# A change to a kernel

A Trainium2 kernel in raw Bass. Each change is traced through the code before it is run; then its result is given, and at the end why.

## The inputs

The reference program's inputs, by name, type and shape:

~~~text
x: float32 [4, 512, 512]
ctx_2048: float32 [4, 1024, 512]
mask_BxS2_bf1: bool [4, 1024]
L0_attn_wq_comp: float32 [512, 128]
L0_attn_wq_up: float32 [128, 2048]
L0_attn_wk: float32 [512, 128]
L0_attn_wv: float32 [512, 128]
L0_attn_q_norm_w: float32 [128]
L0_attn_k_norm_w: float32 [128]
L0_attn_sink_logit: float32 [16]
L0_attn_out_w1: float32 [4, 512, 512]
L0_attn_out_w2: float32 [2048, 512]
L0_xattn_Wq: float32 [512, 512]
L0_xattn_Wk: float32 [512, 128]
L0_xattn_Wv: float32 [512, 128]
L0_xattn_Wo: float32 [512, 512]
L0_ffn_w_gate: float32 [2048, 512]
L0_ffn_w_up: float32 [2048, 512]
L0_ffn_w_down: float32 [512, 2048]
~~~

## The kernel

This version passes the check below. Parts that the changes do not touch are left out, as marked.

~~~python
import concourse.bass as bass
from concourse import mybir
from contextlib import ExitStack
F32 = mybir.dt.float32
F32R = mybir.dt.float32r
BF16 = mybir.dt.bfloat16
U8 = mybir.dt.uint8
U32 = mybir.dt.uint32
ALU = mybir.AluOpType
ACT = mybir.ActivationFunctionType
AXX = mybir.AxisListType.X
P = 128
B, T, D = 4, 512, 512
DC = D // P
TILES = B * T // P
TPB = T // P
H1 = 16
G1 = 4
GROUPS = H1 // G1
STEPS = TILES * GROUPS
SPB = TPB * GROUPS
ROT = 64
# ... lines 23 to 26 left out
FFN_CHUNKS = 24
MAGIC = 1.5 * 2.0 ** 23
EPS_Q = 1e-5
BIG = 1e30
# ... lines 31 to 39 left out
        def sem(name):
            return stack.enter_context(nc.semaphore("x_" + name))
# ... lines 42 to 61 left out
def decoder_layer(nc, ins, out):
# ... lines 63 to 66 left out
    with ExitStack() as stack:
        shared = stack.enter_context(nc.sbuf_tensor("shared", [P, 9216], F32))
# ... lines 69 to 90 left out
def phase_self_attention(nc, x_rows, x1_rows, wq_comp, wq_up, wk, wv, q_norm_w, k_norm_w, sink,
                         w1t, w2, c_rope, c_window, c_ident, shared, w_mean, ident, ident_bf, rows, x1_stored, ffn_w, ffn_quant, ffn_total, fetch):
    with ExitStack() as stack:
        def sb(name, shape, dt=F32):
            return stack.enter_context(nc.sbuf_tensor("a_" + name, shape, dt))
# ... lines 96 to 98 left out
        def sem(name):
            sems.append(stack.enter_context(nc.semaphore("a_" + name)))
            return sems[-1]
# ... lines 102 to 104 left out
        window = sb("window", [P, 4 * P])
# ... lines 106 to 117 left out
        f_abs = shared[:, 0:4096].rearrange("p (s n) -> p s n", s=4)
        f_raw = shared[:, 4096:6144].rearrange("p (s n) -> p s n", s=2)
        f_quant = shared[:, 6144:8192].bitcast(BF16).rearrange("p (s n) -> p s n", s=4)
        f_part = sb("f_part", [P, FFN_CHUNKS])
# ... lines 122 to 125 left out
        f_clip = sb("f_clip", [P, 1])
        w12_hi = sb("w12_hi", [P, H1, D], F32R)
        w12_lo = sb("w12_lo", [P, H1, D], F32R)
# ... lines 129 to 137 stand in the diff
        mv = sb("mv", [P, 2])
        ln_var = sb("ln_var", [P, 1])
        ln_rstd = sb("ln_rstd", [P, 1])
# ... lines 141 to 147 left out
        k_ss = sb("k_ss", [P, 2])
        k_r = sb("k_r", [P, 1])
        qcT_hi = sb("qcT_hi", [P, 2, P], F32R)
# ... lines 151 to 159 stand in the diff
        qT_hi = sb("qT_hi", [P, 2, G1, P], F32R)
        qT_lo = sb("qT_lo", [P, 2, G1, P], F32R)
        s_max = sb("s_max", [P, 2, G1])
        neg_max = sb("neg_max", [P, 2, G1])
        sink_arg = sb("sink_arg", [P, 2, G1])
        sink_exp = sb("sink_exp", [P, 2, G1])
# ... lines 166 to 173 stand in the diff
        ps_pT = ps("ps_pT")
        ps_qT = ps("ps_qT")
        ps_a = ps("ps_a")
        ps_out = ps("ps_out")
        ps_front = ps("ps_front")
# ... lines 179 to 189 left out
        proj_made, v_ready, qck_ready = (
            sem(n) for n in ("proj_made", "v_ready", "qck_ready"))
# ... lines 192 to 196 left out
            sem(n) for n in ("up_made", "q_ready", "q_sq_ready", "q_ss_ready", "q_eps_ready", "q_r_ready", "neg_r_ready"))
        q_mul_ready, q_rope_ready = sem("q_mul_ready"), sem("q_rope_ready")
        qT_made, qT_hi_ready, qT_lo_ready = sem("qT_made"), sem("qT_hi_ready"), sem("qT_lo_ready")
# ... lines 200 to 206 stand in the diff
        f_raw_in = [sem(f"f_raw_in{j}") for j in range(2)]
        f_stored = [sem(f"f_stored{j}") for j in range(4)]
        f_sum_out, f_all_in = sem("f_sum_out"), sem("f_all_in")
        f_part_ready, f_sum_ready, f_total_ready, f_mean_ready, f_scale_ready = (
            sem(n) for n in ("f_part_ready", "f_sum_ready", "f_total_ready", "f_mean_ready", "f_scale_ready"))
        f_round_ready, f_clip_ready, f_quant_ready = (sem(n) for n in ("f_round_ready", "f_clip_ready", "f_quant_ready"))
        CS = range(-9, STEPS + 3)
        def blocks(t):
            n4 = t % TPB
# ... lines 216 to 221 stand in the diff
            return range(4) if c == -8 else range(2 * (c + 9), 2 * (c + 9) + 2) if -8 < c < -1 else []
        def merge_bank(m):
            return (ps_s[:, 0:2, :].rearrange("p a n -> p (a n)"), ps_s[:, 2:4, :].rearrange("p a n -> p (a n)"), ps_pT[:, :], ps_qT[:, :])[m % 4]
# ... lines 225 to 236 left out
        def raw_part(m):
            at = rows[:, m - 5, :] if m >= 5 else work[:, m * 512:(m + 1) * 512]
# ... lines 239 to 242 left out
        def _(sp):
# ... lines 244 to 266 left out
            def load_abs(k):
                if k == 0:
                    sp.wait_ge(w12_made, H1)
                if k >= 4:
                    sp.wait_ge(f_part_ready, k - 3)
                sp.dma_start(chunk_view(f_abs[:, k % 4, :], k), ffn_source(k)).then_inc(f_abs_in[k % 4], 16)
# ... lines 273 to 287 left out
            for c in range(STEPS + 3):
# ... lines 289 to 298 left out
                if c == 52:
                    for j in range(4):
                        sp.wait_ge(f_stored[j], 16 * (FFN_CHUNKS // 4))
                    sp.wait_ge(f_part_ready, FFN_CHUNKS)
# ... lines 303 to 313 left out
        def _(act):
            act.dma_start(ident[:, :], c_ident).then_inc(const_in, 16)
            act.dma_start(rope[:, :, :, :], c_rope.rearrange("(j p) a c -> p j a c", p=P)).then_inc(const_in, 16)
            act.dma_start(window[:, :], c_window).then_inc(const_in, 16)
# ... lines 318 to 323 left out
            act.activation(ident_r[:, :], ident[:, :], ACT.Copy).then_inc(round_ready, 1)
            act.activation(ident_bf[:, :], ident[:, :], ACT.Copy).then_inc(round_ready, 1)
            act.activation(window_r[:, :], window[:, P:2 * P], ACT.Copy, scale=-1.0).then_inc(round_ready, 1)
            def split_part(m):
                act.wait_ge(part_in[m], 16)
                act.activation(parts[m][1], raw_part(m), ACT.Copy).then_inc(part_hi_ready, 1)
            for c in CS:
                for m in {-7: (0, 1, 2), -4: (3, 4), -3: (5, 6)}.get(c, ()):
                    split_part(m)
                t = tile_of(c, 6)
                if t is not None:
                    act.wait_ge(hT_made, t + 1)
                    act.activation(hT_hi[:, :, :], ps_front[:, :].rearrange("p (a b) -> p a b", a=DC), ACT.Copy)\
                        .then_inc(hT_hi_ready, 1)
                t = tile_of(c, 5)
                if t is not None:
                    act.wait_ge(proj_made, t + 1)
# ... lines 341 to 349 stand in the diff
                if t is not None:
                    act.wait_ge(k_r_ready, t + 1)
                    act.wait_ge(k_w_ready, t + 1)
                    act.activation(qck[:, P:], qck[:, P:], ACT.Copy, scale=k_r[:, :]).then_inc(k_hat_ready, 1)
                t = tile_of(c, 3)
                if t is not None:
                    act.wait_ge(qckT_made, t + 1)
                    act.activation(qcT_hi[:, t % 2, :], ps_front[:, 0:P], ACT.Copy).then_inc(qckT_hi_ready, 1)
                    if t >= 4:
                        act.wait_ge(scores_made, 4 * (t - 2))
                    act.activation(kT_hi[:, t % TPB * P:t % TPB * P + P], ps_front[:, P:2 * P], ACT.Copy).then_inc(qckT_hi_ready, 1)
                for m in merged_heads(c):
                    act.wait_ge(w12_made, m + 1)
                    act.activation(w12_hi[:, m, :], merge_bank(m), ACT.Copy).then_inc(w12_hi_ready, 1)
                if 0 <= c - 24 < FFN_CHUNKS:
# ... lines 365 to 367 left out
                    act.activation(f_raw[:, k % 2, :], f_raw[:, k % 2, :], ACT.Copy, scale=f_scale[:, k // 8:k // 8 + 1], bias=MAGIC)\
                        .then_inc(f_round_ready, 1)
                if 0 <= c - 2 < STEPS:
                    k = c - 2
                    act.wait_ge(a_made, k + 1)
                    act.activation(aT_hi[:, k % 2, :], ps_a[:, :], ACT.Copy).then_inc(aT_hi_ready, 1)
                if 0 <= c + 1 < STEPS:
                    k = c + 1
                    act.wait_ge(qT_made, k + 1)
                    act.activation(qT_hi[:, k % 2], ps_qT[:, :].rearrange("p (a b) -> p a b", a=G1), ACT.Copy).then_inc(qT_hi_ready, 1)
                if 0 <= c < STEPS:
                    act.wait_ge(neg_max_ready, 4 * c + 4)
                    if c >= 2:
                        act.wait_ge(pT_made, c - 1)
                        act.wait_ge(den_ready, c - 1)
                    for j in range(G1):
                        act.activation(p[:, c % 2, j, :], ps_s[:, j, 0:P], ACT.Exp, scale=q_r[:, c % 4, j:j + 1],
# ... lines 385 to 390 stand in the diff
                    if k >= 4:
                        act.wait_ge(f_stored[k % 4], 16 * (k // 4))
                    act.activation(f_quant[:, k % 4, :], f_raw[:, k % 2, :], ACT.Relu, scale=-1.0, bias=f_clip[:, :])\
                        .then_inc(f_clip_ready, 1)
                t = tile_of(c, 8)
                if t is not None:
# ... lines 397 to 401 left out
                if 0 <= c + 3 < STEPS:
# ... lines 403 to 406 left out
                    act.activation(q[:, k % 2], ps_up[:, :].rearrange("p (a b) -> p a b", a=G1), ACT.Copy).then_inc(q_ready, 1)
        @block.vector
        def _(dve):
# ... lines 410 to 412 left out
            dve.tensor_tensor(out=qk_w[:, :], in0=norm_w[:, 0, :], in1=norm_w[:, 1, :], op=ALU.mult).then_inc(const_ready, 1)
            dve.tensor_scalar(neg_sinks[:, :], sinks[:, :], -1.0, None, ALU.mult).then_inc(const_ready, 1)
            dve.wait_ge(const_ready, 4)
            def split_part(m):
                dve.wait_ge(part_hi_ready, m + 1)
                dve.tensor_tensor(out=parts[m][2], in0=raw_part(m), in1=parts[m][1].bitcast(F32), op=ALU.subtract)\
                    .then_inc(part_lo_ready, 1)
            for c in CS:
                t = tile_of(c, 9)
                if t is not None:
# ... lines 423 to 427 left out
                    dve.tensor_scalar(ln_var[:, :], mv[:, 1:2], EPS_LN, None, ALU.add).then_inc(var_ready, 1)
                t = tile_of(c, 8)
                if t is not None:
                    dve.wait_ge(rstd_ready, t + 1)
                    dve.tensor_scalar(ln_bias[:, :], mv[:, 0:1], ln_rstd[:, :], -1.0, ALU.mult, ALU.mult).then_inc(bias_ready, 1)
                for m in {-7: (0, 1, 2), -4: (3, 4), -3: (5, 6)}.get(c, ()):
                    split_part(m)
                if 0 <= c - 25 < FFN_CHUNKS:
                    k = c - 25
                    dve.wait_ge(f_clip_ready, k + 1)
                    dve.tensor_scalar(f_quant[:, k % 4, :], f_quant[:, k % 4, :], 2.0, 1.0, ALU.min, ALU.subtract).then_inc(f_quant_ready, 1)
                t = tile_of(c, 6)
                if t is not None:
                    dve.wait_ge(hT_hi_ready, t + 1)
                    dve.tensor_tensor(out=hT_lo[:, :, :], in0=ps_front[:, :].rearrange("p (a b) -> p a b", a=DC),
                                      in1=hT_hi[:, :, :].bitcast(F32), op=ALU.subtract).then_inc(hT_lo_ready, 1)
                t = tile_of(c, 5)
                if t is not None:
                    dve.wait_ge(k_ss_ready, t + 1)
                    dve.tensor_scalar(k_ss[:, 1:2], k_ss[:, 0:1], 1.0 / P, EPS_RMS, ALU.mult, ALU.add).then_inc(k_eps_ready, 1)
                t = tile_of(c, 3)
                if t is not None:
                    dve.wait_ge(qckT_hi_ready, 2 * t + 2)
                    dve.tensor_tensor(out=qcT_lo[:, t % 2, :], in0=ps_front[:, 0:P], in1=qcT_hi[:, t % 2, :].bitcast(F32),
                                      op=ALU.subtract).then_inc(qckT_lo_ready, 1)
                    cols = slice(t % TPB * P, t % TPB * P + P)
                    dve.tensor_tensor(out=kT_lo[:, cols], in0=ps_front[:, P:2 * P], in1=kT_hi[:, cols].bitcast(F32),
                                      op=ALU.subtract).then_inc(qckT_lo_ready, 1)
                if c % 4 == 2 and 0 <= (c - 6) // 4 < TILES:
# ... lines 457 to 460 left out
                    dve.tensor_tensor(out=x1[:, t % 2, :], in0=ps_out[:, :], in1=xt[:, t % XR1, :], op=ALU.add).then_inc(x1_ready, 1)
                for m in merged_heads(c):
                    dve.wait_ge(w12_hi_ready, m + 1)
                    dve.tensor_tensor(out=w12_lo[:, m, :], in0=merge_bank(m), in1=w12_hi[:, m, :].bitcast(F32), op=ALU.subtract)\
                        .then_inc(w12_lo_ready, 1)
                if 0 <= c < STEPS:
                    g = c % 4
                    dve.wait_ge(scores_made, c + 1)
                    if len(blocks(c // 4)) == 2:
                        dve.copy_predicated(ps_s[:, :, 0:P], own_place, ps_s[:, :, P:2 * P]).then_inc(placed, 1)
                        dve.wait_ge(placed, two_blocks(c + 1))
                    dve.tensor_reduce(out=s_max[:, c % 2, :], in_=ps_s[:, :, 0:P], axis=AXX, op=ALU.max).then_inc(s_max_ready, 1)
                    dve.wait_ge(s_max_ready, c + 1)
                    dve.wait_ge(neg_r_ready, c + 1)
                    for j in range(G1):
                        dve.tensor_scalar(neg_max[:, c % 2, j:j + 1], s_max[:, c % 2, j:j + 1], neg_r[:, c % 4, j:j + 1],
                                          neg_sinks[:, G1 * g + j:G1 * g + j + 1], ALU.mult, ALU.min).then_inc(neg_max_ready, 1)
                if 0 <= c - 2 < STEPS:
                    k = c - 2
                    dve.wait_ge(aT_hi_ready, k + 1)
                    dve.tensor_tensor(out=aT_lo[:, k % 2, :], in0=ps_a[:, :], in1=aT_hi[:, k % 2, :].bitcast(F32), op=ALU.subtract)\
                        .then_inc(aT_lo_ready, 1)
                if 0 <= c + 1 < STEPS:
                    k = c + 1
                    dve.wait_ge(q_r_ready, k + 1)
                    dve.tensor_scalar(neg_r[:, k % 4, :], q_r[:, k % 4, :], -1.0, None, ALU.mult).then_inc(neg_r_ready, 1)
# ... lines 487 to 512 stand in the diff
                        dve.tensor_reduce(out=f_sum[:, m:m + 1], in_=f_part[:, 8 * m:8 * m + 8], axis=AXX, op=ALU.add).then_inc(f_sum_ready, 1)
                    if c in (14, 22, 30):
                        m = c // 8 - 1
                        dve.wait_ge(f_all_in, 16 * (m + 1))
                        dve.tensor_reduce(out=f_total[:, m:m + 1], in_=f_all[:, m, :], axis=AXX, op=ALU.add).then_inc(f_total_ready, 1)
                        dve.wait_ge(f_total_ready, m + 1)
                        dve.tensor_scalar(w_mean[:, m:m + 1], f_total[:, m:m + 1], 1.0 / (D * F), EPS_Q, ALU.mult, ALU.max)\
                            .then_inc(f_mean_ready, 1)
                        dve.wait_ge(f_mean_ready, m + 1)
                        dve.reciprocal(f_scale[:, m:m + 1], w_mean[:, m:m + 1]).then_inc(f_scale_ready, 1)
# ... lines 523 to 528 stand in the diff
            pool.wait_ge(const_in, 96)
            def rotate(x, tmp, n4, heads, mul_ready, count, rope_ready):
                cos = rope[:, n4, 0:2, :].rearrange("p a c -> p (a c)").unsqueeze(1).to_broadcast([P, heads, ROT])
                nsin = rope[:, n4, 2:3, :].to_broadcast([P, heads, 32])
                psin = rope[:, n4, 3:4, :].to_broadcast([P, heads, 32])
                pool.tensor_tensor(out=tmp[:, :, 0, :], in0=x[:, :, 0:ROT], in1=cos, op=ALU.mult).then_inc(mul_ready, 1)
                pool.tensor_tensor(out=tmp[:, :, 1, 0:32], in0=x[:, :, 32:64], in1=nsin, op=ALU.mult).then_inc(mul_ready, 1)
                pool.tensor_tensor(out=tmp[:, :, 1, 32:64], in0=x[:, :, 0:32], in1=psin, op=ALU.mult).then_inc(mul_ready, 1)
                pool.wait_ge(mul_ready, count)
                pool.tensor_tensor(out=x[:, :, 0:ROT], in0=tmp[:, :, 0, :], in1=tmp[:, :, 1, :], op=ALU.add).then_inc(rope_ready, 1)
            for c in CS:
                t = tile_of(c, 9)
                if t is not None:
                    pool.wait_ge(var_ready, t + 1)
                    pool.tensor_tensor(out=ln_rstd[:, :], in0=ln_var[:, :], in1=half_neg[:, 0:1], op=ALU.pow).then_inc(rstd_ready, 1)
                if 0 <= c + 2 < STEPS:
# ... lines 545 to 548 left out
                    pool.tensor_tensor(out=q_sq[:, :, :], in0=q[:, k % 2], in1=q[:, k % 2], op=ALU.mult).then_inc(q_sq_ready, 1)
                    pool.wait_ge(q_sq_ready, k + 1)
                    rotate(q[:, k % 2], q_t, (k // 4) % TPB, G1, q_mul_ready, 3 * k + 3, q_rope_ready)
                t = tile_of(c, 5)
                if t is not None:
                    pool.wait_ge(k_ss_ready, t + 1)
                    rotate(qck[:, P:].unsqueeze(1), k_t[:, :, :].unsqueeze(1), t % TPB, 1, k_mul_ready, 3 * t + 3, k_rope_ready)
# ... lines 556 to 558 left out
                    pool.tensor_tensor(out=qck[:, P:], in0=qck[:, P:], in1=qk_w[:, :], op=ALU.mult).then_inc(k_w_ready, 1)
                if 0 <= c < STEPS:
                    g = c % 4
                    pool.wait_ge(neg_max_ready, 4 * c + 4)
                    pool.tensor_tensor(out=sink_arg[:, c % 2, :], in0=neg_max[:, c % 2, :], in1=sinks[:, G1 * g:G1 * g + G1],
                                       op=ALU.add).then_inc(sink_arg_ready, 1)
                    pool.wait_ge(sink_exp_ready, c + 1)
                    pool.wait_ge(exp_ready, 4 * c + 4)
                    pool.tensor_tensor(out=den[:, c % 2, :], in0=row_sum[:, c % 2, :], in1=sink_exp[:, c % 2, :], op=ALU.add)\
                        .then_inc(den_ready, 1)
                    pool.wait_ge(inv_ready, c + 1)
                    pool.tensor_tensor(out=p[:, c % 2, :, :], in0=p[:, c % 2, :, :],
                                       in1=inv_den[:, c % 2, :].unsqueeze(2).to_broadcast([P, G1, P]), op=ALU.mult).then_inc(p_ready, 1)
                if 0 <= c + 2 < STEPS:
# ... lines 573 to 578 stand in the diff
                pe.matmul(out_ap, hi, rhs_hi, start=start, stop=False)
                pe.matmul(out_ap, hi, rhs_lo, start=False, stop=False)
                return pe.matmul(out_ap, lo, rhs_hi, start=False, stop=stop)
            def front_bank_free(c):
                for s in range(c, c - 5, -1):
                    t = tile_of(s, 7)
                    if t is not None:
                        pe.wait_ge(hT_lo_ready, t + 1)
                        return
                    t = tile_of(s, 6)
                    if t is not None:
                        pe.wait_ge(v_ready, t + 1)
                        pe.wait_ge(qck_ready, t + 1)
                        return
                    t = tile_of(s, 4)
                    if t is not None:
                        pe.wait_ge(qckT_lo_ready, 2 * t + 2)
                        return
            for c in CS:
# ... lines 598 to 616 left out
                if 0 <= c < STEPS:
                    t, g = divmod(c, 4)
                    blk = blocks(t)
                    w = P * len(blk)
                    keys = slice(blk[0] * P, blk[0] * P + w)
# ... lines 622 to 628 left out
                    if len(blk) == 1:
                        for j in range(0, G1, 2):
                            pe.matmul(ps_s[:, j:j + 2, 0:w], ident_r[:, :], window_r[:, :].unsqueeze(1).to_broadcast([P, 2, w]),
                                      start=True, stop=False)
                    for j in range(G1):
                        last = three(ps_s[:, j, 0:w], qT_hi[:, c % 2, j, :], qT_lo[:, c % 2, j, :], kT_hi[:, keys], kT_lo[:, keys],
                                     len(blk) == 2, len(blk) == 2 or j % 2 == 1)
                    last.then_inc(scores_made, 1)
# ... lines 637 to 649 stand in the diff
                    pe.wait_ge(q_rope_ready, k + 1)
                    if k:
                        pe.wait_ge(qT_lo_ready, k)
# ... lines 653 to 655 left out
                        last = pe.transpose(ps_qT[:, j * P:(j + 1) * P], q[:, k % 2, j, :], ident[:, :])
                    last.then_inc(qT_made, 1)
                if 0 <= c - 1 < STEPS:
# ... lines 659 to 667 stand in the diff
                if 0 <= c + 3 < STEPS:
                    k = c + 3
                    t, g = divmod(k, 4)
# ... lines 671 to 677 left out
                    three(ps_up[:, :], qcT_hi[:, t % 2, :], qcT_lo[:, t % 2, :], up_hi[:, cols], up_lo[:, cols], True, True)\
                        .then_inc(up_made, 1)
                t = tile_of(c, 7)
                if t is not None:
                    pe.wait_ge(h_ready, t + 1)
                    front_bank_free(c - 1)
                    for a in range(DC):
                        last = pe.transpose(ps_front[:, a * P:(a + 1) * P], h[:, a * P:(a + 1) * P], ident[:, :])
                    last.then_inc(hT_made, 1)
                t = tile_of(c, 6)
                if t is not None:
# ... lines 689 to 692 left out
                    for a in range(DC):
                        last = three(ps_front[:, 0:3 * P], hT_hi[:, a, :], hT_lo[:, a, :], w_hi[:, a, :], w_lo[:, a, :],
                                     a == 0, a == DC - 1)
                    last.then_inc(proj_made, 1)
                t = tile_of(c, 4)
                if t is not None:
                    pe.wait_ge(k_hat_ready, t + 1)
                    front_bank_free(c - 1)
                    for a in range(2):
                        last = pe.transpose(ps_front[:, a * P:(a + 1) * P], qck[:, a * P:(a + 1) * P], ident[:, :])
                    last.then_inc(qckT_made, 1)
                if 0 <= c - 2 < STEPS:
# ... lines 705 to 709 left out
                    for j in range(G1):
                        hh, cols = G1 * g + j, slice(j * P, (j + 1) * P)
                        last = three(ps_out[:, :], aT_hi[:, k % 2, cols], aT_lo[:, k % 2, cols], w12_hi[:, hh, :], w12_lo[:, hh, :],
# ... lines 713 to 717 left out
S = 1024
KB = S // P
MASKED = 2.0 ** 127
HEADS = B * HX
ROWS = 3 * DH
def phase_cross_attention(nc, x1_rows, x2_rows, ctx_t, mask, wo, c_slopes, c_slope_cols, c_key_rows, c_max_rows, shared, ident, rows, x1_stored,
                          x2_stored, fetch, ffn_quant, ffn_in, ffn_x, ffn_x_in, hq_first, first_max):
    with ExitStack() as stack:
        def sb(name, shape, dt=F32):
            return stack.enter_context(nc.sbuf_tensor("x_" + name, shape, dt))
# ... lines 728 to 730 left out
        def sem(name):
            sems.append(stack.enter_context(nc.semaphore("x_" + name)))
            return sems[-1]
# ... lines 734 to 768 left out
        ps_a = ps("ps_a", (P, 2, 512))
# ... lines 770 to 950 left out
        def _(act):
# ... lines 952 to 967 left out
            def evacuate(name, i, b):
                act.wait_ge(job_made, jobs_until(name, i, b))
                if name == "K":
# ... lines 971 to 973 left out
                    act.activation(k_hi[:, i * 512:(i + 1) * 512], ps_j[:, :], ACT.Copy).then_inc(job_hi_ready, 1)
                if name == "Q":
# ... lines 976 to 979 left out
                    act.activation(q_hi[:, :], ps_j[:, :], ACT.Copy, scale=QSCALE).then_inc(job_hi_ready, 1)
                if name == "V":
                    if b >= 2:
                        act.wait_ge(pv_done, 4 * HX * (b - 1))
                    act.activation(V[:, b % 2, 4 * i:4 * i + 4, :, 0:DH], ps_j[:, :].rearrange("p (t g d) -> p t g d", g=GX, d=DH),
                                   ACT.Copy).then_inc(job_hi_ready, 1)
            def first_k(i):
                act.wait_ge(first_k_made, i + 1)
                act.activation(k_hi[:, i * 512:(i + 1) * 512], ps_b[:, i, :], ACT.Copy).then_inc(first_k_hi_ready, 1)
            def key_rows_of(groups):
                act.activation(K[ROWS:ROWS + 7, groups, :], key_rows[ROWS:ROWS + 7, :].unsqueeze(1).broadcast_to(
                    [7, groups.stop - groups.start, S]), ACT.Copy).then_inc(k_rows_ready, 1)
# ... lines 992 to 1002 left out
            def first_q_hi(i):
                act.wait_ge(first_q_made, i + 1)
                act.activation(q_stage(i, 0)[0], (ps_j[:, :], ps_x[:, :])[i], ACT.Copy, scale=QSCALE).then_inc(first_q_hi_ready, 1)
            act.wait_ge(first_q_made, 1)
            for j in range(2):
                act.activation(Q[0:DH, j, :], ps_j[j * DH:(j + 1) * DH, :], ACT.Copy, scale=QSCALE).then_inc(first_heads_hi_ready, 1)
            for j in range(2):
                act.wait_ge(first_heads_hi_ready, j + 1)
                act.activation(Q[DH:2 * DH, j, :], Q[0:DH, j, :].bitcast(F32), ACT.Copy).then_inc(first_heads_dup_ready, 1)
# ... lines 1012 to 1015 left out
            for c, r in UNITS:
                v, b = 4 * c + r, c // HX
                work = 0 <= c < HEADS
# ... lines 1019 to 1039 left out
                if r == 3 and c >= 1:
# ... lines 1041 to 1044 left out
                    act.activation(pv_lo, ps_o[k % 2][DH:2 * DH, :], ACT.Copy).then_inc(o_copied, 1)
# ... lines 1046 to 1049 left out
                if (c, r) == (HEADS, 0):
                    act.wait_ge(first_max_ready, 3)
                    act.activation(first_row, first_row, ACT.Copy, scale=first_max[:, 2:3], bias=MAGIC).then_inc(first_round_ready, 1)
# ... lines 1053 to 1055 left out
                if work:
# ... lines 1057 to 1061 left out
                    act.activation(p_hi[:, r], p[:, v % 3], ACT.Copy).then_inc(hi_ready, 1)
        @block.vector
        def _(dve):
# ... lines 1065 to 1078 left out
            def first_mask_to_row():
                dve.wait_ge(mask_in, 16)
                for j in range(2):
                    dve.tensor_scalar(mask_row[32 * j:32 * j + 1, :], mask_u8[32 * j:32 * j + 1, j * 512:(j + 1) * 512],
                                       MASKED, MASKED, ALU.mult, ALU.subtract).then_inc(mask_ready, 1)
            def valid(b):
                dve.wait_ge(mask_in, 16 * (b + 1))
                dve.tensor_reduce(out=any_valid[:, b % 2:b % 2 + 1], in_=mask_u8[:, :], axis=AXX, op=ALU.max).then_inc(valid_ready, 1)
            def evacuate(name, i, b):
# ... lines 1088 to 1094 left out
                if name == "Q":
                    dve.wait_ge(job_hi_ready, highs_until[(name, i, b)])
                    dve.scalar_tensor_tensor(out=q_lo[:, :], in0=ps_j[:, :], scalar=QSCALE, in1=q_hi[:, :].bitcast(F32),
                                             op0=ALU.mult, op1=ALU.subtract).then_inc(job_read, 1)
                if name == "V":
                    dve.wait_ge(job_hi_ready, highs_until[(name, i, b)])
                    at = V[:, b % 2, 4 * i:4 * i + 4, :, :]
                    dve.tensor_tensor(out=at[:, :, :, DH:2 * DH],
                                      in0=ps_j[:, :].rearrange("p (t g d) -> p t g d", g=GX, d=DH),
                                      in1=at[:, :, :, 0:DH].bitcast(F32), op=ALU.subtract).then_inc(job_read, 1)
                if name == "out":
                    residual(ps_j, TPB * b + i)
            def residual(bank, k):
                dve.wait_ge(res_in[k % 3], 16 * (k // 3 + 1))
                dve.tensor_tensor(out=x1t[:, k % 3, :], in0=bank[:, :], in1=x1t[:, k % 3, :], op=ALU.add).then_inc(job_read, 1)
            def last_residual(bank, i):
# ... lines 1111 to 1115 left out
                dve.tensor_tensor(out=last_rows(i), in0=bank, in1=last_rows(i), op=ALU.add).then_inc(job_read, 1)
# ... lines 1117 to 1159 left out
            def first_q_lo(i):
                hi, lo = q_stage(i, 0)
                dve.wait_ge(first_q_hi_ready, i + 1)
                dve.scalar_tensor_tensor(out=lo, in0=(ps_j[:, :], ps_x[:, :])[i], scalar=QSCALE, in1=hi.bitcast(F32),
                                         op0=ALU.mult, op1=ALU.subtract).then_inc(first_q_ready, 1)
            dve.wait_ge(first_q_made, 1)
            for j in range(2):
                dve.wait_ge(first_heads_hi_ready, j + 1)
                dve.scalar_tensor_tensor(out=Q[2 * DH:3 * DH, j, :], in0=ps_j[j * DH:(j + 1) * DH, :], scalar=QSCALE,
                                         in1=Q[0:DH, j, :].bitcast(F32), op0=ALU.mult, op1=ALU.subtract).then_inc(first_heads_lo_ready, 1)
            first_q_lo(0)
            for c, r in UNITS:
# ... lines 1172 to 1186 left out
                if r == 2 and 0 <= c + 1 < HEADS:
                    dve.wait_ge(max_made, c + 2)
                    dve.tensor_tensor(out=Q[ROWS:ROWS + 7, (c + 1) % HX, :].rearrange("a (j n) -> a j n", j=TPB),
                                      in0=ps_x[0:7, 0:P].unsqueeze(1).to_broadcast([7, TPB, P]),
                                      in1=max_places.rearrange("a (j n) -> a j n", j=TPB), op=ALU.mult).then_inc(max_row_ready, 1)
# ... lines 1192 to 1204 left out
                if (c, r) == (HEADS - 1, 1):
                    dve.wait_ge(first_rstd_ready, 1)
                    dve.tensor_scalar(ln_bias[:, 0:1], mv[:, 0, 0:1], ln_rstd[:, 0:1], -1.0, ALU.mult, ALU.mult).then_inc(first_bias_ready, 1)
                if (c, r) == (HEADS - 1, 3):
# ... lines 1209 to 1212 left out
                    dve.tensor_scalar(first_max[:, 1:2], first_max[:, 0:1], EPS_Q, 1.0 / QB, ALU.max, ALU.mult).then_inc(first_max_ready, 1)
# ... lines 1214 to 1230 left out
        def _(pool):
            def deviations(b):
                pool.wait_ge(mv_ready, TPB * (b + 1))
                pool.tensor_tensor(out=ln_var[:, :], in0=mv[:, :, 1], in1=eps[:, :], op=ALU.add).then_inc(var_ready, 1)
                pool.wait_ge(var_ready, b + 1)
                pool.tensor_tensor(out=ln_rstd[:, :], in0=ln_var[:, :], in1=half_neg[:, :], op=ALU.pow).then_inc(rstd_ready, 1)
            def normalise(G):
# ... lines 1238 to 1241 left out
                pool.tensor_tensor(out=aT[:, G % (GX + 1), :], in0=num[:, G % 2, :], in1=den[:, G % 2, :], op=ALU.mult).then_inc(aT_ready, 1)
# ... lines 1243 to 1252 left out
            for c, r in UNITS:
                v, b, hh = 4 * c + r, c // HX, c % HX
                if 0 <= c < HEADS:
# ... lines 1256 to 1260 left out
                    pool.tensor_tensor(out=p_lo[:, v % 3], in0=p[:, v % 3], in1=p_hi[:, r].bitcast(F32), op=ALU.subtract).then_inc(lo_ready, 1)
# ... lines 1262 to 1265 left out
                if (c, r) == (HEADS - 1, 0):
                    pool.wait_ge(first_mv_ready, 1)
                    pool.tensor_tensor(out=ln_var[:, 0:1], in0=mv[:, 0, 1:2], in1=eps[:, 0:1], op=ALU.add).then_inc(first_var_ready, 1)
# ... lines 1269 to 1275 left out
            for k in range(TPB):
                cols = slice(k * P, (k + 1) * P)
                pool.wait_ge(inv_ready, 4 * G + k + 1)
                pool.tensor_tensor(out=aT[:, G % (GX + 1), cols], in0=num[:, G % 2, cols], in1=den[:, G % 2, cols], op=ALU.mult).then_inc(aT_ready, 1)
# ... lines 1280 to 1433 left out
def phase_feed_forward(nc, x2_rows, out_rows, c_had, shared, ident, ident_bf, x2_stored, w_mean, ffn_quant, ffn_in, ffn_x, ffn_x_in, hq_first, first_max):
    with ExitStack() as stack:
        def sb(name, shape, dt=F32):
            return stack.enter_context(nc.sbuf_tensor("f_" + name, shape, dt))
# ... lines 1438 to 1440 left out
        def sem(name):
            sems.append(stack.enter_context(nc.semaphore("f_" + name)))
            return sems[-1]
# ... lines 1444 to 1505 left out
        def between_quarters(eng, n, q):
# ... lines 1507 to 1511 left out
            eng.tensor_tensor(out=o[:, :, 0, :], in0=a[:, :, 0, :], in1=a[:, :, 1, :], op=ALU.add).then_inc(fC_ready, 1)
            eng.tensor_tensor(out=o[:, :, 1, :], in0=a[:, :, 0, :], in1=a[:, :, 1, :], op=ALU.subtract).then_inc(fC_ready, 1)
# ... lines 1514 to 1516 left out
            eng.tensor_tensor(out=fA[:, q * 512:(q + 1) * 512], in0=fC[:, 0:512], in1=fC[:, 512:], op=ALU.add).then_inc(fA_ready, 1)
            eng.tensor_tensor(out=fA[:, (q + 1) * 512:(q + 2) * 512], in0=fC[:, 0:512], in1=fC[:, 512:], op=ALU.subtract)\
                .then_inc(fA_ready, 1)
        def between_halves(eng, n, half):
# ... lines 1521 to 1523 left out
            eng.tensor_tensor(out=fB[:, n % 2, half * 1024:(half + 1) * 1024], in0=fA[:, 0:1024], in1=fA[:, 1024:],
                               op=ALU.subtract if half else ALU.add).then_inc(fB_ready, 1)
# ... lines 1526 to 1542 left out
        def _(act):
# ... lines 1544 to 1546 left out
            def quantise(m, half):
                part = zr[:, m % 2, half * 1024:(half + 1) * 1024]
                act.activation(part, part, ACT.Copy, scale=z_max[:, 3:4], bias=MAGIC).then_inc(z_round_ready, 1)
# ... lines 1550 to 1554 left out
            for c in steps:
                i, n = c % 4, c // 4
                if c == 1:
                    act.wait_ge(had_in, 16)
                    act.activation(had[:, :, :], had_raw[:, :, :], ACT.Copy).then_inc(had_ready, 1)
# ... lines 1560 to 1565 left out
                if i == 1 and quarter(c, 13):
# ... lines 1567 to 1570 left out
                    act.activation(zqT[:, 0], ps_q[:, :, :], ACT.Copy, bias=1.0 - QB).then_inc(zqT_ready, 1)
# ... lines 1572 to 1585 left out
                if i == 2 and 1 <= n + 1 < TILES:
# ... lines 1587 to 1589 left out
                    act.activation(hr[:, :], h[:, :], ACT.Copy, scale=h_max[:, 2:3], bias=MAGIC).then_inc(hr_ready, 1)
# ... lines 1591 to 1596 left out
                if quarter(c, 7):
# ... lines 1598 to 1601 left out
                    act.activation(zr[:, m % 2, j * 512:(j + 1) * 512], ps_z[c % 2][:, :], ACT.Copy).then_inc(zr_ready, 1)
# ... lines 1603 to 1608 left out
        def _(dve):
            dve.memset(half_neg[:, :], -0.5).then_inc(const_ready, 1)
            dve.memset(clip_bias[:, :], MAGIC + QB - 1.0).then_inc(const_ready, 1)
            for c in steps:
                i, n = c % 4, c // 4
                if i == 1 and quarter(c, 17):
# ... lines 1615 to 1618 left out
                    dve.scalar_tensor_tensor(out=y_out[:, m % 2, :], in0=ps_d[:, :], scalar=z_deq[:, m % 4:m % 4 + 1],
                                             in1=xt[m % XR], op0=ALU.mult, op1=ALU.add).then_inc(out_ready, 1)
# ... lines 1621 to 1788 left out
def shape_constants():
# ... lines 1790 to 1796 left out
    window = np.concatenate([np.where(j > q, 0, BIG), np.where(j <= q, 0, BIG), j >= q, j < q], axis=1).astype(f)
# ... lines 1798 to 1800 left out
    last = np.arange(S, dtype=f) - (S - 1)
# ... lines 1802 to 1826 left out
~~~

## The check

Each version is built for the chip and then run in the instruction-level simulator with its race detector on. The run must end, and the outputs must be finite and agree with the reference within bounds. A version can fail by a data race, a semaphore race, a deadlock, NaN or inf, wrong values, a read of memory that it has not written, or a refusal by the build. The simulator fills memory that was never written with NaN and refuses most reads of bytes that still belong to an earlier tile.

## Change 1, to the kernel above

~~~diff
--- before.py
+++ after.py
@@ -129,9 +129,11 @@
         work = sb("work", [P, 5 * 512])
         p = work[:, 0:1024].rearrange("p (s j n) -> p s j n", s=2, j=G1)
         own_place = window[:, 0:P].bitcast(U32).unsqueeze(1).to_broadcast([P, G1, P])
-        own_part = window[:, 2 * P:3 * P].unsqueeze(1).to_broadcast([P, G1, P])
         prev_part = window[:, 3 * P:4 * P].unsqueeze(1).to_broadcast([P, G1, P])
         x1 = rows[:, 0:2, :]
+        v = work[:, 1024:1408].rearrange("p (s n) -> p s n", s=3)
+        dv = work[:, 1408:1536]
+        q_t = work[:, 1536:2048].rearrange("p (j a n) -> p j a n", j=G1, a=2)
         q_sq = work[:, 2048:2560].rearrange("p (j n) -> p j n", j=G1)
         xt = sb("xt", [P, XR1, D])
         stats = sb("stats", [P, 6])
@@ -151,9 +153,11 @@
         qcT_lo = sb("qcT_lo", [P, 2, P], F32R)
         kT_hi = sb("kT_hi", [P, TPB * P], F32R)
         kT_lo = sb("kT_lo", [P, TPB * P], F32R)
-        v = sb("v", [P, TPB, P])
+        v_hi = sb("v_hi", [P, 2, P], F32R)
+        v_lo = sb("v_lo", [P, 2, P], F32R)
+        dv_hi = sb("dv_hi", [P, 2, P], F32R)
+        dv_lo = sb("dv_lo", [P, 2, P], F32R)
         q = sb("q", [P, 2, G1, P])
-        q_t = sb("q_t", [P, G1, 2, ROT])
         q_ss = sb("q_ss", [P, 2, G1])
         q_r = sb("q_r", [P, 4, G1])
         neg_r = sb("neg_r", [P, 4, G1])
@@ -166,8 +170,10 @@
         row_sum = sb("row_sum", [P, 2, G1])
         den = sb("den", [P, 2, G1])
         inv_den = sb("inv_den", [P, 2, G1])
-        pT_own = sb("pT_own", [P, G1 * P])
-        pT_prev = sb("pT_prev", [P, G1 * P])
+        pT_hi = sb("pT_hi", [P, G1 * P], F32R)
+        pT_lo = sb("pT_lo", [P, G1 * P], F32R)
+        pT_prev_hi = sb("pT_prev_hi", [P, G1 * P], F32R)
+        pT_prev_lo = sb("pT_prev_lo", [P, G1 * P], F32R)
         aT_hi = sb("aT_hi", [P, 2, G1 * P], F32R)
         aT_lo = sb("aT_lo", [P, 2, G1 * P], F32R)
         ps_s = ps("ps_s", (P, G1, 256))
@@ -200,7 +206,10 @@
         scores_made, s_max_ready, neg_max_ready = sem("scores_made"), sem("s_max_ready"), sem("neg_max_ready")
         sink_arg_ready, sink_exp_ready, exp_ready, den_ready, inv_ready, p_ready = (
             sem(n) for n in ("sink_arg_ready", "sink_exp_ready", "exp_ready", "den_ready", "inv_ready", "p_ready"))
-        placed, pT_made, pT_own_ready, pT_prev_ready = (sem(n) for n in ("placed", "pT_made", "pT_own_ready", "pT_prev_ready"))
+        placed, pT_made, pT_hi_ready, pT_lo_ready, pT_prev_hi_ready, pT_prev_lo_ready = (
+            sem(n) for n in ("placed", "pT_made", "pT_hi_ready", "pT_lo_ready", "pT_prev_hi_ready", "pT_prev_lo_ready"))
+        v_hi_ready, v_lo_ready, dv_ready, dv_hi_ready, dv_lo_ready = (
+            sem(n) for n in ("v_hi_ready", "v_lo_ready", "dv_ready", "dv_hi_ready", "dv_lo_ready"))
         a_made, aT_hi_ready, aT_lo_ready = sem("a_made"), sem("aT_hi_ready"), sem("aT_lo_ready")
         out_made, x1_ready = sem("out_made"), sem("x1_ready")
         f_abs_in = [sem(f"f_abs_in{j}") for j in range(4)]
@@ -216,6 +225,8 @@
             return [n4 - 1, n4] if n4 else [n4]
         def two_blocks(k):
             return SPB // 4 * 3 * (k // SPB) + max(0, k % SPB - GROUPS)
+        def two_block_tiles(t):
+            return t - (t + TPB - 1) // TPB
         def tile_of(c, ahead):
             return (c + ahead) // 4 if (c + ahead) % 4 == 0 and 0 <= (c + ahead) // 4 < TILES else None
         def merged_heads(c):
@@ -341,9 +352,10 @@
                     if t:
                         act.wait_ge(qckT_made, t)
                     act.activation(qck[:, :], ps_front[:, 0:2 * P], ACT.Copy).then_inc(qck_ready, 1)
-                    if t >= 4:
-                        act.wait_ge(a_made, 4 * (t - 2))
-                    act.activation(v[:, t % TPB, :], ps_front[:, 2 * P:3 * P], ACT.Copy).then_inc(v_ready, 1)
+                    if t >= 3:
+                        act.wait_ge(v_lo_ready, t - 2)
+                        act.wait_ge(dv_ready, two_block_tiles(t - 1))
+                    act.activation(v[:, t % 3, :], ps_front[:, 2 * P:3 * P], ACT.Copy).then_inc(v_ready, 1)
                     act.wait_ge(qck_ready, t + 1)
                     act.activation(k_sq[:, :], qck[:, P:], ACT.Square, accum_out=k_ss[:, 0:1]).then_inc(k_ss_ready, 1)
                 t = tile_of(c, 4)
@@ -385,6 +397,27 @@
                                        bias=neg_max[:, c % 2, j:j + 1], accum_out=row_sum[:, c % 2, j:j + 1]).then_inc(exp_ready, 1)
                     act.wait_ge(sink_arg_ready, c + 1)
                     act.activation(sink_exp[:, c % 2, :], sink_arg[:, c % 2, :], ACT.Exp).then_inc(sink_exp_ready, 1)
+                if 0 <= c - 1 < STEPS:
+                    k = c - 1
+                    act.wait_ge(pT_made, k + 1)
+                    if k:
+                        act.wait_ge(a_made, k)
+                    if len(blocks(k // 4)) == 2:
+                        act.wait_ge(pT_prev_hi_ready, two_blocks(k + 1))
+                    act.activation(pT_hi[:, :], ps_pT[:, :], ACT.Copy).then_inc(pT_hi_ready, 1)
+                t = tile_of(c, 1)
+                if t is not None:
+                    act.wait_ge(v_ready, t + 1)
+                    if t >= 2:
+                        act.wait_ge(a_made, 4 * (t - 1))
+                    act.activation(v_hi[:, t % 2, :], v[:, t % 3, :], ACT.Copy).then_inc(v_hi_ready, 1)
+                t = tile_of(c, 0)
+                if t is not None and t % TPB:
+                    act.wait_ge(dv_ready, two_block_tiles(t + 1))
+                    act.activation(dv_hi[:, t % 2, :], dv[:, :], ACT.Copy).then_inc(dv_hi_ready, 1)
+                if 0 <= c < FFN_CHUNKS:
+                    act.wait_ge(f_abs_in[c % 4], 16 * (c // 4 + 1))
+                    act.activation(f_abs[:, c % 4, :], f_abs[:, c % 4, :], ACT.Abs, accum_out=f_part[:, c:c + 1]).then_inc(f_part_ready, 1)
                 if 0 <= c - 24 < FFN_CHUNKS:
                     k = c - 24
                     act.wait_ge(f_round_ready, k + 1)
@@ -487,26 +520,18 @@
                     dve.wait_ge(qT_hi_ready, k + 1)
                     dve.tensor_tensor(out=qT_lo[:, k % 2], in0=ps_qT[:, :].rearrange("p (a b) -> p a b", a=G1),
                                       in1=qT_hi[:, k % 2].bitcast(F32), op=ALU.subtract).then_inc(qT_lo_ready, 1)
-                if 0 <= c - 1 < STEPS:
+                if 0 <= c - 1 < STEPS and len(blocks((c - 1) // 4)) == 2:
                     k = c - 1
                     dve.wait_ge(pT_made, k + 1)
-                    if k:
-                        dve.wait_ge(a_made, k)
-                    dve.tensor_tensor(out=pT_own[:, :].rearrange("p (a b) -> p a b", a=G1), in0=ps_pT[:, :].rearrange("p (a b) -> p a b", a=G1),
-                                      in1=own_part, op=ALU.mult).then_inc(pT_own_ready, 1)
-                    if len(blocks(k // 4)) == 2:
-                        dve.tensor_tensor(out=pT_prev[:, :].rearrange("p (a b) -> p a b", a=G1), in0=ps_pT[:, :].rearrange("p (a b) -> p a b", a=G1),
-                                          in1=prev_part, op=ALU.mult).then_inc(pT_prev_ready, 1)
+                    dve.wait_ge(a_made, k)
+                    dve.tensor_tensor(out=pT_prev_hi[:, :].rearrange("p (a b) -> p a b", a=G1), in0=ps_pT[:, :].rearrange("p (a b) -> p a b", a=G1),
+                                      in1=prev_part, op=ALU.mult).then_inc(pT_prev_hi_ready, 1)
                 if 0 <= c + 2 < STEPS:
                     k = c + 2
                     dve.wait_ge(q_sq_ready, k + 1)
                     dve.tensor_reduce(out=q_ss[:, k % 2, :], in_=q_sq[:, :, :], axis=AXX, op=ALU.add).then_inc(q_ss_ready, 1)
                     dve.wait_ge(q_ss_ready, k + 1)
                     dve.tensor_scalar(q_ss[:, k % 2, :], q_ss[:, k % 2, :], P * EPS_RMS, None, ALU.add).then_inc(q_eps_ready, 1)
-                    if 0 <= c < FFN_CHUNKS:
-                        dve.wait_ge(f_abs_in[c % 4], 16 * (c // 4 + 1))
-                        dve.tensor_reduce(out=f_part[:, c:c + 1], in_=f_abs[:, c % 4, :], axis=AXX, op=ALU.add,
-                                          apply_absolute_value=True).then_inc(f_part_ready, 1)
                     if c in (8, 16, 24):
                         m = c // 8 - 1
                         dve.wait_ge(f_part_ready, 8 * m + 8)
@@ -523,6 +548,17 @@
                 if 0 <= c < STEPS:
                     dve.wait_ge(den_ready, c + 1)
                     dve.reciprocal(inv_den[:, c % 2, :], den[:, c % 2, :]).then_inc(inv_ready, 1)
+                if 0 <= c - 1 < STEPS:
+                    k = c - 1
+                    dve.wait_ge(pT_hi_ready, k + 1)
+                    if k:
+                        dve.wait_ge(a_made, k)
+                    dve.tensor_tensor(out=pT_lo[:, :], in0=ps_pT[:, :], in1=pT_hi[:, :].bitcast(F32), op=ALU.subtract).then_inc(pT_lo_ready, 1)
+                    if len(blocks(k // 4)) == 2:
+                        dve.wait_ge(pT_lo_ready, k + 1)
+                        dve.tensor_tensor(out=pT_prev_lo[:, :].rearrange("p (a b) -> p a b", a=G1),
+                                          in0=pT_lo[:, :].bitcast(F32).rearrange("p (a b) -> p a b", a=G1),
+                                          in1=prev_part, op=ALU.mult).then_inc(pT_prev_lo_ready, 1)
         @block.gpsimd
         def _(pool):
             pool.wait_ge(const_ready, 4)
@@ -573,6 +609,21 @@
                     k = c + 2
                     pool.wait_ge(q_eps_ready, k + 1)
                     pool.tensor_tensor(out=q_r[:, k % 4, :], in0=q_ss[:, k % 2, :], in1=half_neg[:, :], op=ALU.pow).then_inc(q_r_ready, 1)
+                t = tile_of(c, 1)
+                if t is not None:
+                    if t % TPB:
+                        pool.wait_ge(v_ready, t + 1)
+                        if two_block_tiles(t):
+                            pool.wait_ge(dv_lo_ready, two_block_tiles(t))
+                        pool.tensor_tensor(out=dv[:, :], in0=v[:, (t - 1) % 3, :], in1=v[:, t % 3, :], op=ALU.subtract).then_inc(dv_ready, 1)
+                    pool.wait_ge(v_hi_ready, t + 1)
+                    pool.tensor_tensor(out=v_lo[:, t % 2, :], in0=v[:, t % 3, :], in1=v_hi[:, t % 2, :].bitcast(F32), op=ALU.subtract)\
+                        .then_inc(v_lo_ready, 1)
+                t = tile_of(c, 0)
+                if t is not None and t % TPB:
+                    pool.wait_ge(dv_hi_ready, two_block_tiles(t + 1))
+                    pool.tensor_tensor(out=dv_lo[:, t % 2, :], in0=dv[:, :], in1=dv_hi[:, t % 2, :].bitcast(F32), op=ALU.subtract)\
+                        .then_inc(dv_lo_ready, 1)
         @block.tensor
         def _(pe):
             def three(out_ap, hi, lo, rhs_hi, rhs_lo, start, stop):
@@ -637,13 +688,18 @@
                 if 0 <= c - 2 < STEPS:
                     k = c - 2
                     blk = blocks(k // 4)
-                    pe.wait_ge(pT_own_ready, k + 1)
+                    t = k // 4
+                    pe.wait_ge(pT_lo_ready, k + 1)
                     if k:
                         pe.wait_ge(aT_lo_ready, k)
-                    last = pe.matmul(ps_a[:, :], v[:, blk[-1], :], pT_own[:, :], start=True, stop=len(blk) == 1)
+                    if k % 4 == 0:
+                        pe.wait_ge(v_lo_ready, t + 1)
+                    last = three(ps_a[:, :], v_hi[:, t % 2, :], v_lo[:, t % 2, :], pT_hi[:, :], pT_lo[:, :], True, len(blk) == 1)
                     if len(blk) == 2:
-                        pe.wait_ge(pT_prev_ready, two_blocks(k + 1))
-                        last = pe.matmul(ps_a[:, :], v[:, blk[0], :], pT_prev[:, :], start=False, stop=True)
+                        if k % 4 == 0:
+                            pe.wait_ge(dv_lo_ready, two_block_tiles(t + 1))
+                        pe.wait_ge(pT_prev_lo_ready, two_blocks(k + 1))
+                        last = three(ps_a[:, :], dv_hi[:, t % 2, :], dv_lo[:, t % 2, :], pT_prev_hi[:, :], pT_prev_lo[:, :], False, True)
                     last.then_inc(a_made, 1)
                 if 0 <= c + 1 < STEPS:
                     k = c + 1
@@ -659,9 +715,9 @@
                     k = c - 1
                     pe.wait_ge(p_ready, k + 1)
                     if k:
-                        pe.wait_ge(pT_own_ready, k)
+                        pe.wait_ge(pT_lo_ready, k)
                     if two_blocks(k):
-                        pe.wait_ge(pT_prev_ready, two_blocks(k))
+                        pe.wait_ge(pT_prev_hi_ready, two_blocks(k))
                     for j in range(G1):
                         last = pe.transpose(ps_pT[:, j * P:(j + 1) * P], p[:, k % 2, j, :], ident[:, :])
                     last.then_inc(pT_made, 1)
~~~

### Trace

1. The diff in order.
   - Views: `own_part` goes. `v` (3 slots), `dv` and `q_t` become views of `work`, columns 1024:1408, 1408:1536 and 1536:2048.
   - SBUF: `v_hi`, `v_lo`, `dv_hi`, `dv_lo` are added and the old `v` and `q_t` removed. Four `pT_*` F32R tensors replace two.
   - Semaphores: two go, nine come. The helper `two_block_tiles` is new.
   - ACT: the guard on the `v` write changes. `pT_hi`, `v_hi`, `dv_hi` and an in-place Abs on `f_abs` are added.
   - DVE: the own product and the abs reduce go. `pT_prev_hi` stays in their place, and `pT_lo` and `pT_prev_lo` come at the end of the trip.
   - Pool: `dv`, `v_lo`, `dv_lo`.
   - PE: `ps_a` takes three or six F32R matmuls. The waits before the `ps_pT` transposes are renamed.

2. Space. The four v/dv tensors are 2·128·4 = 1 KiB each, so +4 KiB. Old `v` and `q_t` give back 2 + 2 KiB. Four pT tensors of 2 KiB replace two, so +4 KiB. The net is +4 KiB per partition. Too many allocations are omitted to form a total. Semaphores grow by seven; that total cannot be formed either.

3. Is the arithmetic the same? The old sum was v_own·(pT·own) + v_prev·(pT·prev). The new one is v_own·pT + (v_prev − v_own)·(pT·prev). With own + prev = 1 these agree. `window` ends in `j >= q, j < q`, which are complements. In a tile with one block `own_part` used to zero key > query, but `window_r` has already put −BIG there, so Exp gives 0. `dv` is `v[(t-1)%3] - v[t%3]`, the right sign. `three(..., True, len(blk) == 1)` followed by `three(..., False, True)` is one accumulation group in one bank, with one start.

4. Does `v` in `work` clobber a weight still being staged? `raw_part(2)` is columns 1024:1536, read by ACT and DVE at c = −7. The first `v` write is at c = −5, t = 0, after `proj_made` 1. That matmul follows `hT_lo_ready`, which front-bank reuse shows as the DVE product of c = −6, queued after the c = −7 split. The Trainium skill gives VectorE a strict FIFO queue. The projection also consumes `w_lo`, 4·384 = 1536 columns, which fits parts 0 to 2. The exact PE waits are left out.

5. `q_t` lies on part 3 (1536:2048), split at c = −4. Its first write is at Pool c = −2, k = 0, after the `q_sq` product, which occupies part 4 and is split later than part 3 on the same DVE queue. Whatever orders `q_sq` after its staging read covers part 3 too. The size is 4·2·64 = 512, which fits, and the columns do not meet `dv` or `q_sq`.

6. Reuse of the three `v` slots. Tile t is written at ACT c = 4t−5. Slot t−3 is read by `v_hi` and `v_lo` of t−3 and by `dv` of t−3 and t−2. For t = 3 the waits are `v_lo_ready` 1 and `dv_ready` two_block_tiles(2) = 1, which is dv of tile 1, the reader of v0. For t = 7: `v_lo_ready` 5 and two_block_tiles(6) = 4, which is tiles 1, 2, 3, 5; tile 5 is the last reader of v4. For t = 15: 13 and two_block_tiles(14) = 10, through tile 13. Every reader is waited for.

7. Reuse of `v_hi[t%2]`. ACT waits `a_made` 4(t−1), so all matmuls of tile t−2 are done. Those matmuls waited for `v_lo_ready` t−1, so Pool's read of the old `v_hi` is done as well. `v_lo` follows `v_hi_ready` t+1 and inherits that wait.

8. Is the single `dv` buffer safe? Pool waits `dv_lo_ready` two_block_tiles(t) before it writes. At t = 5 that is 3, the products of tiles 1 to 3, and each `dv_lo` followed its `dv_hi`. `dv_hi[t%2]` is written at ACT c = 4t after the `a_made` wait at c = 4t−1. PE takes `dv_lo_ready` two_block_tiles(t+1) at k = 4t. This holds.

9. `ps_pT` bank. With two blocks DVE reads first (`pT_prev_hi`), ACT waits `pT_prev_hi_ready` two_blocks(k+1), and DVE's `pT_lo` waits `pT_hi_ready`. PE's next transpose waits `pT_lo_ready` k and `pT_prev_hi_ready` two_blocks(k). At k = 4, two_blocks(5) = 1; at k = 16, two_blocks(17) = 12 and no previous product is due. No two engines hold the bank together.

10. SBUF pT tensors. Each writer waits `a_made` k, the previous consumer. PE's wait on `pT_prev_lo_ready` also covers DVE's read of `pT_lo`, and `pT_lo_ready` covers `pT_hi`. `pT_prev_hi` is covered through `pT_hi_ready`.

11. Does anything cycle? At c = 4: Pool's p of k = 3 is done in trip 3; PE scores 4, makes a of k = 2 with `pT_lo_ready` 3 from trip 3, then transposes k = 3. ACT exp 4 needs DVE maxima, which come before DVE's pT work. ACT then does `pT_hi` 3 and `dv_hi` 1 with `dv_ready` 1 from Pool trip 3. Pool's `dv_lo` comes last, and DVE's `pT_lo` follows `inv_den`. At c = −1 ACT makes `v_hi` 0 and Pool `v_lo` 0, before PE's first use at c = 2. At the last trip, c = 66, only out work remains. Every edge points to an earlier trip or an earlier place.

12. Abs on ACT. `f_part_ready` increments when the instruction ends, and the DMA into slot k%4 waits k−3, so the in-place write precedes the reload. DVE's sum at c = 8 waits 8, given by ACT trips 0 to 7. Could ACT stall on `f_abs_in`? At c = 0 load 0 needs `w12_made` 16, whose merges lie at c ≤ −2. The issue points of the loads are left out; the same trip was awaited on DVE before. The Trainium skill says the accumulator output adds results along the free dimension and lists abs as a filler in every table set.

13. Operands. Pool touches only SBUF. DVE products have one PSUM input, or two SBUF inputs starting at partition 0. All matmul operands are F32R, written as F32R by ACT, DVE or Pool. `.bitcast(F32)` is used on every read back.

14. No fault was found. The riskiest access is the `v` overwrite in `work`; `act.wait_ge(v_lo_ready, t - 2)` and `act.wait_ge(dv_ready, two_block_tiles(t - 1))` close its later trips and the projection dependency its first. What remains open is the unseen SBUF total and unseen aliases of `work`. The forecast is a pass.

Verdict before the run: it passes the check (chance of passing: 83 in 100).

### Result

The version passed the check. It also gave the right result on a Trainium2 chip.

## Why change 1 passed

A near version failed with a data race:

~~~text
PsumBankConflict: PSUM bank conflict (core 0): Activation READ(a_ps_pT) and the earlier DVE READ(a_ps_pT) both use PSUM bank 2, partitions 0-31, and nothing orders them: the earlier instruction is DVE instruction #129 and engine Activation is only synchronized with DVE instructions through #125.
Prior Instruction I-2368 : DVE TensorTensor wait:S[a_a_made]>=4 out=[dt.float32r@a_pT_prev_hi_set:[[512, 128], [1, 512]]] in=[dt.float32@a_ps_pT_set:[[512, 128], [1, 512]], dt.float32@a_window_set+384:[[512, 128], [0, 4], [1, 128]]] op=AluOpType.mult  update:S[a_pT_prev_hi_ready]++1
[cut]
~~~

From that version to this one:

~~~diff
--- before.py
+++ after.py
@@ -403,4 +403,6 @@
                     if k:
                         act.wait_ge(a_made, k)
+                    if len(blocks(k // 4)) == 2:
+                        act.wait_ge(pT_prev_hi_ready, two_blocks(k + 1))
                     act.activation(pT_hi[:, :], ps_pT[:, :], ACT.Copy).then_inc(pT_hi_ready, 1)
                 t = tile_of(c, 1)
~~~

The weakest place is `ps_pT`, which the change gives a second reading engine in the attention steps. In the kernel before, apart from the weight merges that read it through `merge_bank` at c <= -2, the printed reads of `ps_pT` were both DVE products, on one queue. Now ACT copies it into `pT_hi`, while DVE still multiplies it by `prev_part`. Both wait for `pT_made` at k + 1, so without a further wait one increment releases both.

In two-block tiles the guard is `act.wait_ge(pT_prev_hi_ready, two_blocks(k + 1))`: DVE reads first, then ACT, and DVE's `pT_lo` follows through `dve.wait_ge(pT_hi_ready, k + 1)`. PE's next transposes wait for `pT_lo_ready` and `pT_prev_hi_ready`. At k = 4 two_blocks(5) = 1, so the first previous product must finish.

The near version lacks only that wait and its `if`. Its message names a DVE TensorTensor waiting for `a_made` >= 4, so k = 4, the first two-block step, writing `pT_prev_hi` from `ps_pT`. The other party is an Activation read of `ps_pT`, by the repair the `pT_hi` copy, ordered only through DVE #125 while the product is #129.

The deciding rule is in the message and in the Trainium skill's PSUM page: two engines on one bank and quadrant must be ordered, reads against reads included. By that page the near version would risk a collision on a chip; no chip run of it is shown.

The trace in hindsight. Step 9 decided it: it orders the DVE product, the ACT copy, `pT_lo` and the next transposes, and its counts (two_blocks(5) = 1, two_blocks(17) = 12) are right. 

Steps 2, 4, 5 and 12 rested partly on left-out lines: the SBUF and semaphore totals, the PE waits before the projection, the wait ahead of `q_sq`, and the issue points of the abs loads. The build and the simulator pass settle that the space sufficed, that the run ended and that the checker found no race there. The chip run gave the right result, and does not by itself prove every order.

To carry over. When a change gives a PSUM bank and quadrant a second reading engine, check that a wait orders the two reads against each other, since a wait on the bank's writer alone releases both together.
